# Start-up reordering: weight-split staging through PSUM, input-statistics batches, weight conversion and widest-weight test, with their semaphores

A Trainium2 kernel in raw Bass, reviewed for correctness before it was run.

## The reference

~~~python
import numpy as np
import jax
import jax.numpy as jnp
def _softmax(x, axis=-1):
    return jax.nn.softmax(x, axis=axis)
def _gelu(x):
    return jax.nn.gelu(x, approximate=True)
def _silu(x):
    return jax.nn.silu(x)
def _sigmoid(x):
    return jax.nn.sigmoid(x)
def _layernorm(x, axis=-1, eps=1e-05):
    m = jnp.mean(x, axis=axis, keepdims=True)
    v = jnp.var(x, axis=axis, keepdims=True)
    return (x - m) / jnp.sqrt(v + eps)
def _scatter_add(tgt, idx, src, axis=0):
    return tgt.at[idx].add(src)
def _segment_sum(src, seg, n):
    return jax.ops.segment_sum(src, seg, n)
kernel_name = 'mk_flamingo_gated_d1_seqx_r8_a9c8e6'
def setup_inputs(seed: int=0):
    np.random.seed(seed)
    _w = jnp.asarray
    def _rec_inputs():
        import jax
        import jax.numpy as jnp
        _rk = jax.random.key(seed)
        x = -0.0003929 + 0.9999 * jax.random.normal(jax.random.fold_in(_rk, 1), (16, 128, 256), jnp.float32)
        _lenS = 128 - jax.random.randint(jax.random.fold_in(_rk, 7), (16,), 0, max(1, 128 // 4) + 1, jnp.int32)
        _lenS2 = 128 - jax.random.randint(jax.random.fold_in(_rk, 8), (16,), 0, max(1, 128 // 4) + 1, jnp.int32)
        _ctx_2048P = jax.random.normal(jax.random.fold_in(_rk, 11), (16, 16, 256), jnp.float32)
        _ctx_2048c = jax.random.dirichlet(jax.random.fold_in(_rk, 511), 0.3 * jnp.ones((16,), jnp.float32), (16, 128))
        _ctx_2048t = jnp.einsum('bsk,bkd->bsd', _ctx_2048c, _ctx_2048P)
        _ctx_2048t = _ctx_2048t * jax.lax.rsqrt(jnp.mean(jnp.square(_ctx_2048t)) + 1e-12) * 0.953939
        ctx_2048 = -0.000514642 + 1.00011 * (_ctx_2048t + 0.3 * jax.random.normal(jax.random.fold_in(_rk, 611), (16, 128, 256), jnp.float32))
        _g = jax.random.normal(jax.random.fold_in(_rk, 9001), (2, 1), jnp.float32)
        _g = jnp.sign(_g) * jnp.maximum(jnp.abs(_g), 1.0) + (_g == 0) * 1.0
        g_xattn = _g[0]
        g_ffn = _g[1]
        return (x, ctx_2048, g_xattn, g_ffn)
    x, ctx_2048, g_xattn, g_ffn = _rec_inputs()
    def _L0_xattn_setup():
        import jax, jax.numpy as jnp
        import numpy as np
        DIM = 256
        NHEADS = 32
        HEAD_DIM = DIM // NHEADS
        EPS = 1e-06
        def _rmsnorm(t):
            return t * jax.lax.rsqrt(jnp.mean(t * t, axis=-1, keepdims=True) + EPS)
        key = jax.random.key(seed)
        kx, kc, kq, kk, kv = jax.random.split(key, 5)
        x = jax.random.normal(kx, (2, 512, DIM), dtype=jnp.float32)
        context = jax.random.normal(kc, (2, 64, DIM), dtype=jnp.float32)
        std = 0.02
        Wq = jax.random.normal(kq, (DIM, DIM), dtype=jnp.float32) * std
        Wk = jax.random.normal(kk, (DIM, DIM), dtype=jnp.float32) * std
        Wv = jax.random.normal(kv, (DIM, DIM), dtype=jnp.float32) * std
        return {'x': x, 'context': context, 'Wq': Wq, 'Wk': Wk, 'Wv': Wv}
    _L0_xattn_all = _L0_xattn_setup()
    _L0_xattn_in = {k: v for k, v in _L0_xattn_all.items() if k in ('Wq', 'Wk', 'Wv')}
    del _L0_xattn_all
    def _L0_ffn_setup():
        import jax, jax.numpy as jnp
        import numpy as np
        DIM = 256
        HID = 704
        ZERO_POINT = 128.0
        def _qlinear(x, wq, scale):
            W = (wq.astype(jnp.float32) - ZERO_POINT) * scale[:, None]
            return jnp.einsum('bsd,hd->bsh', x, W)
        key = jax.random.key(seed)
        ks = jax.random.split(key, 7)
        B, S = (4, 256)
        sg = jax.random.uniform(ks[1], (HID,)) * (0.02 / np.sqrt(DIM)) + 0.0001
        su = jax.random.uniform(ks[3], (HID,)) * (0.02 / np.sqrt(DIM)) + 0.0001
        sd = jax.random.uniform(ks[5], (DIM,)) * (0.02 / np.sqrt(HID)) + 0.0001
        return {'x': jax.random.normal(ks[0], (B, S, DIM), dtype=jnp.float32), 'wq_gate': jax.random.randint(ks[2], (HID, DIM), 0, 32, dtype=jnp.int32), 's_gate': sg, 'wq_up': jax.random.randint(ks[4], (HID, DIM), 0, 32, dtype=jnp.int32), 's_up': su, 'wq_down': jax.random.randint(ks[6], (DIM, HID), 0, 32, dtype=jnp.int32), 's_down': sd}
    _L0_ffn_all = _L0_ffn_setup()
    _L0_ffn_in = {k: v for k, v in _L0_ffn_all.items() if k in ('wq_gate', 's_gate', 'wq_up', 's_up', 'wq_down', 's_down')}
    del _L0_ffn_all
    return {'x': x, 'ctx_2048': ctx_2048, 'g_xattn': g_xattn, 'g_ffn': g_ffn, 'L0_xattn_Wq': _L0_xattn_in['Wq'], 'L0_xattn_Wk': _L0_xattn_in['Wk'], 'L0_xattn_Wv': _L0_xattn_in['Wv'], 'L0_ffn_wq_gate': _L0_ffn_in['wq_gate'], 'L0_ffn_s_gate': _L0_ffn_in['s_gate'], 'L0_ffn_wq_up': _L0_ffn_in['wq_up'], 'L0_ffn_s_up': _L0_ffn_in['s_up'], 'L0_ffn_wq_down': _L0_ffn_in['wq_down'], 'L0_ffn_s_down': _L0_ffn_in['s_down']}
def reference(x, ctx_2048, g_xattn, g_ffn, L0_xattn_Wq, L0_xattn_Wk, L0_xattn_Wv, L0_ffn_wq_gate, L0_ffn_s_gate, L0_ffn_wq_up, L0_ffn_s_up, L0_ffn_wq_down, L0_ffn_s_down):
    import jax
    import jax.numpy as jnp
    def _L0_xattn_ref(x, context, Wq, Wk, Wv):
        import jax, jax.numpy as jnp
        import numpy as np
        DIM = 256
        NHEADS = 32
        HEAD_DIM = DIM // NHEADS
        EPS = 1e-06
        def _rmsnorm(t):
            return t * jax.lax.rsqrt(jnp.mean(t * t, axis=-1, keepdims=True) + EPS)
        b, n, _ = x.shape
        m = context.shape[1]
        q = x @ Wq.T
        k_raw = context @ Wk.T
        v_raw = context @ Wv.T
        q = q.reshape(b, n, NHEADS, HEAD_DIM).transpose(0, 2, 1, 3)
        kv = jnp.concatenate([k_raw, v_raw], axis=-1)
        kv = kv.reshape(b, m, NHEADS, HEAD_DIM, 2)
        k = kv[..., 0].transpose(0, 2, 1, 3)
        v = kv[..., 1].transpose(0, 2, 1, 3)
        q = _rmsnorm(q)
        k = _rmsnorm(k)
        scale = HEAD_DIM ** (-0.5)
        scores = jnp.einsum('bhnd,bhmd->bhnm', q, k) * scale
        attn = jax.nn.softmax(scores, axis=-1)
        out = jnp.einsum('bhnm,bhmd->bhnd', attn, v)
        return out.transpose(0, 2, 1, 3).reshape(b, n, NHEADS * HEAD_DIM)
    def _L0_ffn_ref(x, wq_gate, s_gate, wq_up, s_up, wq_down, s_down):
        import jax, jax.numpy as jnp
        import numpy as np
        DIM = 256
        HID = 704
        ZERO_POINT = 128.0
        def _qlinear(x, wq, scale):
            W = (wq.astype(jnp.float32) - ZERO_POINT) * scale[:, None]
            return jnp.einsum('bsd,hd->bsh', x, W)
        gate = _qlinear(x, wq_gate, s_gate)
        gate = jax.nn.silu(gate)
        up = _qlinear(x, wq_up, s_up)
        return _qlinear(gate * up, wq_down, s_down)
    x = x + jnp.tanh(g_xattn[0]) * _L0_xattn_ref(_layernorm(x, axis=-1), ctx_2048, L0_xattn_Wq, L0_xattn_Wk, L0_xattn_Wv)
    x = x + jnp.tanh(g_ffn[0]) * _L0_ffn_ref(_layernorm(x, axis=-1), L0_ffn_wq_gate, L0_ffn_s_gate, L0_ffn_wq_up, L0_ffn_s_up, L0_ffn_wq_down, L0_ffn_s_down)
    return x
_drawn_inputs = setup_inputs
def setup_inputs(seed=0):
    import zlib
    import numpy as np
    out = dict(_drawn_inputs(seed))
    spreads = {}
    factors = {'L0_ffn_s_gate': 8.0, 'L0_ffn_s_up': 8.0, 'L0_ffn_s_down': 8.0}
    for name, (base, spread) in spreads.items():
        noise = np.random.default_rng([zlib.crc32(name.encode()), seed]).standard_normal(out[name].shape)
        drawn = base * np.exp(spread * noise) if base else spread * noise
        out[name] = jnp.asarray(drawn.astype(out[name].dtype))
    for name, factor in factors.items():
        out[name] = (out[name] * factor).astype(out[name].dtype)
    return out
~~~

## The kernel before

This version passed the check below.

Parts that the change does not touch are left out, as marked.

~~~python
from contextlib import ExitStack
import concourse.bass as bass
from concourse import mybir
ALU = mybir.AluOpType
ACT = mybir.ActivationFunctionType
AX = mybir.AxisListType
F32 = mybir.dt.float32
F32R = mybir.dt.float32r
F16 = mybir.dt.float16
I32 = mybir.dt.int32
P = 128
HD = 8
LN_EPS = 1e-5
RMS_EPS = 1e-6
ZERO_POINT = 128.0
MID_SCALE = 0.375 ** 0.2
NEWTON_EXCESS = 0.001
START_SCALE = (0.5 * MID_SCALE / (1 - NEWTON_EXCESS)) ** (1 / 3)
START_BITS = 1593900416.0
ROOT_STEPS = 7
UNIT = 64.0
F32R_INTEGERS = 4096.0
BLOCK = 32
SLOTW = HD + 1
HEADS_PER_OCTET = 8
LOOP = True
def build_program(nc, x, ctx, g_xattn, g_ffn, Wq, Wk, Wv, wq_gate, s_gate, wq_up, s_up, wq_down, s_down, out):
    B, S, D = x.shape
    HID = wq_gate.shape[0]
    H = D // HD
    KC = D // P
    NJ = -(-HID // P)
    LAST = HID - (NJ - 1) * P
    PAIRS = B // 2
    OCTETS = H // HEADS_PER_OCTET
    GROUPS = H // 4
    TOK = 2 * S
# ... lines 38 to 44 left out
    TASKS = ["turn0", "ffn2", "out0", "stackq0", "stackk0", "qk0", "v0", "ffn3", "ffn4", "turn1", "ffn5",
             "out1", "stackq1", "stackk1", "qk1", "turn2", "v1", "y0", "y1", "ffn0", "ffn1"]
    PREP = {"ffn2": 0, "ffn3": 1, "ffn4": 2, "ffn5": 3, "turn2": 4, "y0": 5, "y1": 6, "ffn0": 7, "ffn1": 8}
    NBANK = 3
# ... lines 49 to 58 left out
    FIRST, FIRST_STEADY, LAST_STEADY = -1, 2, PAIRS - 3
# ... lines 60 to 65 left out
    BATCHES = ((0, 1), (1, 4), (4, B))
    def since(v, least):
        return v >= least if isinstance(v, int) else True
    with ExitStack() as stack:
        def sb(name, shape, dt=F32):
            return stack.enter_context(nc.sbuf_tensor(name, shape, dt))
        def sem(name):
            return stack.enter_context(nc.semaphore(name))
# ... lines 74 to 81 left out
        dn_raw = sb("dn_raw", [P, KC, HID])
        gu_hi = sb("gu_hi", [P, NJ, 2, KC, P], F32R)
        gu_lo = sb("gu_lo", [P, NJ, 2, KC, P], F32R)
        dn_hi = sb("dn_hi", [P, NJ, D], F32R)
        dn_lo = sb("dn_lo", [P, NJ, D], F32R)
        minus_zero_point = sb("minus_zero_point", [P, 1])
        weight_max = sb("weight_max", [P, 4])
        weight_max_row = sb("weight_max_row", [1, P])
        wide_max = sb("wide_max", [1, 1])
        wide = sb("wide", [1, 1], I32)
        scales = sb("scales", [P, 3, NJ])
        half_gate = sb("half_gate", [P, NJ])
        down_scale = sb("down_scale", [P, D])
# ... lines 95 to 133 left out
        score_ps = [stack.enter_context(nc.psum_tensor(f"score_ps{i}", [P, HEADS_PER_OCTET, P], F32)) for i in range(2)]
        pv_ps = stack.enter_context(nc.psum_tensor("pv_ps", [P, 512], F32))
        bank = [stack.enter_context(nc.psum_tensor(f"bank{i}", [P, 512], F32)) for i in range(NBANK)]
# ... lines 137 to 202 left out
                return x_all[:, b, :]
            return x_all[:, bass.ds(b, 1), :].rearrange("p a d -> p (a d)")
        def dram_tile(t, b):
            if isinstance(b, int):
                return t[b]
            return t[bass.ds(b, 1)].rearrange("a s d -> (a s) d")
        def head_view(n, part):
            per, first, count = ((3, 0, 8), (2, 24, 4))[part]
            return bass.AP(v_blocks, (n * H + first) * BLOCK,
                           [[2 * H * BLOCK, P], [per * BLOCK, count], [BLOCK + SLOTW, per], [1, HD]])
        def run(eng, iteration, first=FIRST):
            for p in range(first, FIRST_STEADY):
                iteration(p)
# ... lines 216 to 231 left out
        def _(sp):
            sp.dma_start(x_all[:, 0, :], x[0]).then_inc(x_loaded[0], 16)
            sp.dma_start(w_raw[:, 0, :, :], Wq.rearrange("(c p) d -> p c d", p=P)).then_inc(w_loaded[0], 16)
            sp.dma_start(ctx_sb[:, 0, :], ctx[0]).then_inc(ctx_loaded[0], 16)
            for c, w in enumerate((Wk, Wv)):
                both = w.rearrange("(p two) d -> p two d", two=2)
                sp.dma_start(w_raw[:, 1:3, c, :], both).then_inc(w_loaded[1], 16)
            sp.dma_start(x_all[:, 1:4, :], x[1:4].rearrange("b p d -> p b d")).then_inc(x_loaded[1], 16)
            sp.dma_start(ctx_sb[:, 1, :], ctx[1]).then_inc(ctx_loaded[1], 16)
            sp.dma_start(gates[:, 0:1], g_xattn.rearrange("(a d) -> a d", a=1).to_broadcast([P, 1])).then_inc(small_loaded, 16)
            sp.dma_start(gates[:, 1:2], g_ffn.rearrange("(a d) -> a d", a=1).to_broadcast([P, 1])).then_inc(small_loaded, 16)
            sp.dma_start(down_scale[:], s_down.rearrange("(a d) -> a d", a=1).to_broadcast([P, D])).then_inc(small_loaded, 16)
            full = (NJ - 1) * P
            for k, s in enumerate((s_gate, s_up)):
                with nc.allow_non_contiguous_dma(reason="704 scales, one to a partition"):
                    sp.dma_start(scales[:, k, 0:NJ - 1], s[0:full].rearrange("(j p) -> p j", p=P)).then_inc(small_loaded, 16)
                sp.dma_start(scales[0:LAST, k, NJ - 1:NJ], s[full:HID].rearrange("(p j) -> p j", j=1)).then_inc(small_loaded, 16)
            for k, w in enumerate((wq_gate, wq_up)):
                sp.dma_start(gu_int[:, k, 0:NJ - 1, :], w[0:full, :].rearrange("(j p) d -> p j d", p=P)).then_inc(ffn_w_loaded, 16)
                sp.dma_start(gu_int[0:LAST, k, NJ - 1, :], w[full:HID, :]).then_inc(ffn_w_loaded, 16)
            sp.dma_start(dn_int[:], wq_down.rearrange("(c p) h -> p c h", p=P)).then_inc(ffn_w_loaded, 16)
            sp.dma_start(x_all[:, 4:B, :], x[4:B].rearrange("b p d -> p b d")).then_inc(x_loaded[2], 16)
            def iteration(p):
                for e in range(2):
                    b = 2 * p + e
                    if isinstance(p, int) and p == 0 and e == 1:
                        sp.wait_ge(w_max_steps, 2)
                        sp.dma_start(weight_max_row[:], weight_max[:, 3:4]).then_inc(w_max_row_loaded, 16)
                    if has_tile(p, b + 1):
                        n = 1 - e
                        k, m = use(p, f"stackk{e}")
                        sp.wait_ge(drained[k], m)
                        if not since(b, 1):
                            sp.wait_ge(km_zeroed, 1)
                        for j in range(4):
                            sp.dma_start(k_masked[BLOCK * j:BLOCK * (j + 1), n, j, :, :],
                                         k_stack[BLOCK * j:BLOCK * (j + 1), n, :, :]).then_inc(km_loaded[n], 16)
                    if has_tile(p, b + 2) and has_tile(p, b + 4):
                        sp.wait_ge(ctx_turned, b + 3)
                        sp.dma_start(ctx_sb[:, e, :], dram_tile(ctx, b + 4)).then_inc(ctx_loaded[e], 16)
                    if e == 1 and (not isinstance(p, int) or p >= 2):
                        for k in range(2):
                            done = 2 * (p - 2) + k
                            sp.wait_ge(result_ready, done + 3)
                            sp.dma_start(dram_tile(out, done), tile_of(done)).then_inc(stored, 16)
            for p in range(FIRST, FIRST_STEADY):
                iteration(p)
# ... lines 279 to 284 left out
            for p in range(PAIRS - 2, PAIRS + 2):
                iteration(p)
            sp.wait_ge(stored, 16 * B)
        @block.gpsimd
        def _(pool):
            nc.gpsimd.memset(ident[:], 0.0).then_inc(ident_zeroed, 1)
            pool.wait_ge(ident_zeroed, 1)
            nc.gpsimd.affine_select(out=ident[:], in_=ident[:], compare_op=ALU.not_equal, fill=1.0, base=0,
                                    pattern=[[-1, P]], channel_multiplier=1).then_inc(ident_ready, 1)
            pool.wait_ge(ident_ready, 1)
            nc.gpsimd.tensor_copy(ident16[:], ident[:]).then_inc(ident16_ready, 1)
            nc.gpsimd.memset(v_blocks[:], 0.0).then_inc(v_zeroed, 1)
            pool.wait_ge(v_zeroed, 1)
            for e in range(2):
                v = v_blocks[:, e, 0:24 * BLOCK].rearrange("p (t c) -> p t c", c=3 * BLOCK)
                for i in range(3):
                    nc.gpsimd.memset(v[:, :, i * (BLOCK + SLOTW) + HD:i * (BLOCK + SLOTW) + HD + 1], 1.0)
                w = v_blocks[:, e, 24 * BLOCK:].rearrange("p (t c) -> p t c", c=2 * BLOCK)
                for i in range(2):
                    nc.gpsimd.memset(w[:, :, i * (BLOCK + SLOTW) + HD:i * (BLOCK + SLOTW) + HD + 1], 1.0)
                last = nc.gpsimd.memset(w[:, :, 3 * SLOTW - 1:3 * SLOTW], 1.0)
            last.then_inc(v_ready_ones, 1)
            nc.gpsimd.memset(y_sb[:, 0, :], 0.0).then_inc(result_ready, 1)
            nc.gpsimd.memset(y_sb[:, 1, :], 0.0).then_inc(result_ready, 1)
            def split_qk(p, e):
                b = 2 * p + e
# ... lines 311 to 321 left out
            def add_attention(p, e):
                b = 2 * p + e - 1
                if has_tile(p, b):
                    k, n = use(p, f"out{e}")
                    pool.wait_ge(drained[k], n)
                    nc.gpsimd.tensor_tensor(tile_of(b), tile_of(b), attn[:], ALU.add).then_inc(x1_ready, 1)
            def add_y(p, e):
                done = 2 * (p - 2) + e
                k, n = use(p, f"y{e}")
                pool.wait_ge(drained[k], n)
                nc.gpsimd.tensor_tensor(y_sb[:, e, :], y_sb[:, e, :], down_scale[:], ALU.mult).then_inc(y_scaled, 1)
                pool.wait_ge(y_scaled, done + 1)
                nc.gpsimd.tensor_tensor(tile_of(done), tile_of(done), y_sb[:, e, :], ALU.add).then_inc(result_ready, 1)
            def qk_norm(p, e):
                b = 2 * p + e
# ... lines 337 to 363 left out
                split_chunks(p, 1, (0, 1))
                if real(p, "y0"):
                    add_y(p, 1)
            run(pool, iteration)
        @block.scalar
        def _(act):
            for m in range(3):
                act.wait_ge(w_turned, m + 1)
                nc.scalar.copy(w_hi[:, :, m * D:(m + 1) * D],
                               score_ps[m % 2][:, 0:4, :].rearrange("p (k a) n -> p k (a n)", k=KC)
                               ).then_inc(w_hi_ready, 1)
            act.wait_ge(small_loaded, 16 * 7)
            nc.scalar.activation(tanh_gates[:], gates[:], ACT.Tanh).then_inc(tanh_ready, 1)
            def convert_weights():
                act.wait_ge(minus_ready, 1)
                act.wait_ge(ffn_w_loaded, 16 * 5)
                for k in range(2):
                    nc.scalar.activation(gu_raw[:, k, 0:NJ - 1, :], gu_int[:, k, 0:NJ - 1, :], ACT.Identity,
                                         bias=minus_zero_point[:])
# ... lines 383 to 385 left out
            def exp_octet(p, e, t):
                b = 2 * p + e
                o = OCTETS * b + t
                if not has_tile(p, b):
                    return
                act.wait_ge(scores_ready, o + 1)
                if since(o, 2):
                    act.wait_ge(pv_done, o - 1)
                nc.scalar.activation(probs[:, t % 2, :], score_ps[t % 2][:].rearrange("p h n -> p (h n)"),
                                     ACT.Exp, scale=float(HD) ** 0.5 / UNIT ** 2).then_inc(probs_ready, 1)
            def drain_pv(p, e):
                b = 2 * p + e
                if has_tile(p, b - 1):
                    act.wait_ge(pv_done, OCTETS * b)
                    nc.scalar.copy(o_turned[:, 1 - e, :], pv_ps[:, 0:3 * P]).then_inc(o_turned_ready, 1)
            def drain_v(p, e):
                b = 2 * p + e
# ... lines 403 to 405 left out
                k, m = use(p, f"v{e}")
                act.wait_ge(filled[k], m)
                if not since(b, 0):
                    act.wait_ge(v_ready_ones, 1)
                src = bank[k][:, 0:24 * HD].rearrange("p (t i d) -> p t i d", i=3, d=HD)
                nc.scalar.copy(head_view(n, 0), src)
                src = bank[k][:, 24 * HD:D].rearrange("p (t i d) -> p t i d", i=2, d=HD)
                nc.scalar.copy(head_view(n, 1), src).then_inc(drained[k], 1)
            def turn_hi(p, e):
                b = 2 * p + e
                if has_tile(p, b + 2):
                    k, m = use(p, f"turn{e}")
                    act.wait_ge(filled[k], m)
                    nc.scalar.copy(xc_hi[:, e, :, :].rearrange("p a n -> p (a n)"), bank[k][:]).then_inc(xc_hi_ready, 1)
            def stack_keys(p, e):
                b = 2 * p + e
                if has_tile(p, b + 1):
                    k, m = use(p, f"stackk{e}")
                    act.wait_ge(filled[k], m)
                    nc.scalar.copy(k_stack[:, 1 - e, :, :].rearrange("p g n -> p (g n)"),
                                   bank[k][:].bitcast(F16)).then_inc(drained[k], 1)
            def square(p, e):
                b = 2 * p + e
                if has_tile(p, b + 2):
                    k, m = use(p, f"qk{e}")
                    act.wait_ge(filled[k], m)
                    if since(b, -1):
                        act.wait_ge(sums_ready, b + 2)
                    nc.scalar.activation(squares[:], bank[k][:], ACT.Square).then_inc(squares_ready, 1)
            def copy_qk(p, e):
                b = 2 * p + e
                if has_tile(p, b + 2):
                    k, m = use(p, f"qk{e}")
                    act.wait_ge(filled[k], m)
                    if since(b, -1):
                        act.wait_ge(unit_ready, b + 2)
                    nc.scalar.copy(qk_raw[:].rearrange("p h d -> p (h d)"), bank[k][:]).then_inc(drained[k], 1)
            def normalize(p, e):
                b = 2 * p + e + 3
                if not has_tile(p, b):
                    return
                if isinstance(b, int):
                    batch = 1 + [b < last for first, last in BATCHES].index(True)
                    act.wait_ge(x_bias_ready, batch)
                    one = slice(b, b + 1)
                else:
                    one = bass.ds(b, 1)
                if since(b, 2):
                    k, m = use(p, "turn0") if e else use(p - 1, "turn1")
                    act.wait_ge(filled[k], m)
                nc.scalar.activation(xn[:, 1 - e, :], tile_of(b), ACT.Identity, bias=x_bias[:, one],
                                     scale=x_root[1][:, one]).then_inc(xn_ready, 1)
            def normalize2(p, e):
                b = 2 * p + e - 1
                if not has_tile(p, b):
                    return
                act.wait_ge(x1_bias_ready, b + 1)
                if since(b, 2):
                    k, m = use(p if e else p - 1, "turn2")
                    act.wait_ge(filled[k], m)
                nc.scalar.activation(x1n[:, 1 - e, :], tile_of(b), ACT.Identity, bias=x1_bias[:], scale=root_y[:, 2 * H:]).then_inc(x1n_ready, 1)
            def drain_y(p, e):
# ... lines 468 to 474 left out
                done = 2 * (p - 2) + e
                act.wait_ge(filled[k], m)
                act.wait_ge(result_ready, done + 1)
                nc.scalar.copy(y_sb[:, e, :], bank[k][:, 0:D]).then_inc(drained[k], 1)
            def tanh_chunk(p, q, j):
                task = f"ffn{j}"
                if not here(p, task):
                    return
                k, m = use(p, task)
                if isinstance(p, int) and p == 0:
                    prep(task, k, m)
                    return
                n = NJ * (p - q) + j
                act.wait_ge(filled[k], m)
                if since(n, 2):
                    act.wait_ge(silu2_ready, n - 1)
                r = rows(j)
                nc.scalar.activation(tanh_g[0:r, j % 2, :], bank[k][0:r, 0:TOK], ACT.Tanh,
                                     scale=half_gate[0:r, j:j + 1]).then_inc(tanh_g_ready, 1)
            def prep(task, k, m):
                part = PREP[task]
                act.wait_ge(filled[k], m)
                if part < NJ:
                    nc.scalar.copy(gu_hi[:, part, :, :, 0:rows(part)],
# ... lines 499 to 505 left out
            def turn2_hi(p):
# ... lines 507 to 509 left out
                if isinstance(p, int) and p == 0:
                    prep("turn2", k, m)
                    return
                act.wait_ge(filled[k], m)
                nc.scalar.copy(x2_hi[:].rearrange("p c n -> p (c n)"), bank[k][:]).then_inc(x2_hi_ready, 1)
            def iteration(p):
                first = isinstance(p, int) and p == 0
                if first:
                    act.wait_ge(scale_steps, 2)
                exp_octet(p, 0, 0)
                drain_pv(p, 0)
                turn_hi(p, 0)
                tanh_chunk(p, 2, 2)
                exp_octet(p, 0, 1)
                normalize(p, 0)
                stack_keys(p, 0)
                square(p, 0)
                exp_octet(p, 0, 2)
                copy_qk(p, 0)
                drain_v(p, 0)
# ... lines 530 to 533 left out
                drain_pv(p, 1)
                turn_hi(p, 1)
                normalize2(p, 0)
                tanh_chunk(p, 2, 5)
                exp_octet(p, 1, 1)
                normalize(p, 1)
                stack_keys(p, 1)
                square(p, 1)
                copy_qk(p, 1)
                exp_octet(p, 1, 2)
                turn2_hi(p)
                drain_v(p, 1)
                drain_y(p, 0)
                exp_octet(p, 1, 3)
                if isinstance(p, int) and p == -1:
                    convert_weights()
                normalize2(p, 1)
                drain_y(p, 1)
                tanh_chunk(p, 1, 0)
                tanh_chunk(p, 1, 1)
            normalize(-2, 1)
            run(act, iteration)
        @block.vector
        def _(dve):
            nc.vector.memset(root_in[:], 1.0)
            nc.vector.memset(weight_max[:], 0.0)
            nc.vector.memset(minus_zero_point[:], -ZERO_POINT).then_inc(minus_ready, 1)
            nc.vector.memset(k_masked[:].bitcast(F32), 0.0).then_inc(km_zeroed, 1)
            def root_chain(buffers, cols, count, before, first=1, last=ROOT_STEPS):
                r_in, y, xy, v, q = (b[:, cols] for b in buffers)
                stt = nc.vector.scalar_tensor_tensor
                steps = (
                    lambda: stt(out=xy, in0=r_in, scalar=-1.0, in1=y, op0=ALU.mult, op1=ALU.mult),
                    lambda: stt(out=v, in0=xy, scalar=1.0, in1=y, op0=ALU.mult, op1=ALU.mult),
# ... lines 568 to 570 left out
                    lambda: stt(out=q, in0=v, scalar=-10 / 3 * MID_SCALE ** 2, in1=v, op0=ALU.add, op1=ALU.mult),
                    lambda: stt(out=y, in0=q, scalar=5 * MID_SCALE ** 4, in1=y, op0=ALU.add, op1=ALU.mult),
                )
                for n in range(first, last + 1):
                    dve.wait_ge(count, before + n)
                    steps[n - 1]().then_inc(count, 1)
            def x_statistics(i):
                first, last = BATCHES[i]
                dve.wait_ge(x_loaded[i], 16)
                for b in range(first, last):
                    nc.vector.bn_stats(x_stats[:, b, :], x_all[:, b, :]).then_inc(x_stats_ready, 1)
                dve.wait_ge(x_stats_ready, last)
                for b in range(first, last):
                    nc.vector.bn_aggr(x_mean_var[:, b, :], x_stats[:, b, :]).then_inc(x_mean_ready, 1)
                dve.wait_ge(x_mean_ready, last)
                nc.vector.tensor_scalar(x_root[0][:, first:last], x_mean_var[:, first:last, 1], LN_EPS, None,
                                        ALU.add).then_inc(x_eps_added, 1)
                dve.wait_ge(x_eps_added, i + 1)
                nc.vector.tensor_scalar(x_root[1][:, first:last].bitcast(I32), x_root[0][:, first:last].bitcast(I32), -0.5,
                                        START_BITS, ALU.mult, ALU.add).then_inc(x_root_steps, 1)
                root_chain(x_root, slice(first, last), x_root_steps, (ROOT_STEPS + 1) * i)
                dve.wait_ge(x_root_steps, (ROOT_STEPS + 1) * (i + 1))
                nc.vector.scalar_tensor_tensor(out=x_bias[:, first:last], in0=x_mean_var[:, first:last, 0], scalar=-1.0,
                                               in1=x_root[1][:, first:last], op0=ALU.mult, op1=ALU.mult).then_inc(x_bias_ready, 1)
            x_statistics(0)
            for m in range(3):
                dve.wait_ge(w_hi_ready, m + 1)
                nc.vector.tensor_tensor(w_lo[:, :, m * D:(m + 1) * D],
                                        score_ps[m % 2][:, 0:4, :].rearrange("p (k a) n -> p k (a n)", k=KC),
                                        w_hi[:, :, m * D:(m + 1) * D].bitcast(F32), ALU.subtract).then_inc(w_lo_ready, 1)
            x_statistics(1)
            def root_inputs(p, e):
                b = 2 * p + e
                if not has_roots(p, b):
                    return
                if has_tile(p, b - 1):
                    dve.wait_ge(stats2_ready, b)
# ... lines 608 to 624 left out
            def x1_offset(p, e):
                b = 2 * p + e
                if has_tile(p, b - 1):
                    dve.wait_ge(root_steps, (ROOT_STEPS + 1) * (b + 3))
                    nc.vector.scalar_tensor_tensor(out=x1_bias[:], in0=x1_mean_var[:, 0:1], scalar=-1.0, in1=root_y[:, 2 * H:],
                                                   op0=ALU.mult, op1=ALU.mult).then_inc(x1_bias_ready, 1)
            def roots(p, e, first, last):
                b = 2 * p + e
                if has_roots(p, b):
# ... lines 634 to 658 left out
            def qk_double(p, e):
# ... lines 660 to 664 left out
                W = HD // 2
# ... lines 666 to 744 left out
            def prep(task, k, m):
                part = PREP[task]
                dve.wait_ge(filled[k], m)
                dve.wait_ge(prep_hi, part + 1)
                if part < NJ:
                    r = rows(part)
                    nc.vector.tensor_tensor(gu_lo[:, part, :, :, 0:r],
                                            bank[k][:].rearrange("p (a c n) -> p a c n", a=2, c=KC)[:, :, :, 0:r],
                                            gu_hi[:, part, :, :, 0:r].bitcast(F32), ALU.subtract).then_inc(drained[k], 1)
                    return
                for a in range(2):
# ... lines 756 to 771 left out
            def prep_y(p, e):
                if isinstance(p, int) and p == 0:
                    prep(f"y{e}", *use(p, f"y{e}"))
            def scale_setup():
                dve.wait_ge(small_loaded, 16 * 7)
                for r, j0, j1 in ((P, 0, NJ - 1), (LAST, NJ - 1, NJ)):
                    nc.vector.tensor_scalar(half_gate[0:r, j0:j1], scales[0:r, 0, j0:j1], 0.5, None, ALU.mult).then_inc(scale_steps, 1)
                dve.wait_ge(scale_steps, 2)
                for r, j0, j1 in ((P, 0, NJ - 1), (LAST, NJ - 1, NJ)):
                    nc.vector.tensor_tensor(scales[0:r, 2, j0:j1], half_gate[0:r, j0:j1], scales[0:r, 1, j0:j1],
                                            ALU.mult).then_inc(scale_steps, 1)
                dve.wait_ge(tanh_ready, 1)
                nc.vector.tensor_scalar(down_scale[:], down_scale[:], tanh_gates[:, 1:2], None, ALU.mult).then_inc(scale_steps, 1)
            def widest_weight():
                dve.wait_ge(w_converted, 1)
                nc.vector.tensor_reduce(weight_max[:, 0:1], gu_raw[:, :, 0:NJ - 1, :], AX.XYZ, ALU.max, apply_absolute_value=True)
                nc.vector.tensor_reduce(weight_max[0:LAST, 1:2], gu_raw[0:LAST, :, NJ - 1, :], AX.XY, ALU.max, apply_absolute_value=True)
                nc.vector.tensor_reduce(weight_max[:, 2:3], dn_raw[:], AX.XY, ALU.max, apply_absolute_value=True).then_inc(w_max_steps, 1)
                dve.wait_ge(w_max_steps, 1)
                nc.vector.tensor_reduce(weight_max[:, 3:4], weight_max[:, 0:3], AX.X, ALU.max).then_inc(w_max_steps, 1)
            def any_wide_weight():
                dve.wait_ge(w_max_row_loaded, 16)
                nc.vector.tensor_reduce(wide_max[:], weight_max_row[:], AX.X, ALU.max).then_inc(w_max_steps, 1)
                dve.wait_ge(w_max_steps, 3)
                nc.vector.tensor_scalar(wide[:], wide_max[:], F32R_INTEGERS, None, ALU.is_gt).then_inc(w_max_steps, 1)
            def iteration(p):
                first = isinstance(p, int) and p == 0
                turn_lo(p, 0)
                gate(p, 2, 2)
                out_reciprocal(p, 0)
                up(p, 2, 2)
                gate_reciprocal(p, 0)
                upper(p, 2, 2)
                out_divide(p, 0)
                stack_queries(p, 0)
                statistics2(p, 0)
                sum_squares(p, 0)
                root_inputs(p, 0)
                roots(p, 0, 1, 4)
                gate(p, 2, 3)
                roots(p, 0, 5, 5)
                up(p, 2, 3)
                roots(p, 0, 6, 6)
                upper(p, 2, 3)
                roots(p, 0, 7, 7)
                if first:
                    widest_weight()
                gate(p, 2, 4)
                x1_offset(p, 0)
                up(p, 2, 4)
                qk_upper(p, 0)
                upper(p, 2, 4)
                qk_double(p, 1)
                turn_lo(p, 1)
                gate(p, 2, 5)
                out_reciprocal(p, 1)
                up(p, 2, 5)
                gate_reciprocal(p, 1)
                upper(p, 2, 5)
                out_divide(p, 1)
                stack_queries(p, 1)
                statistics2(p, 1)
                sum_squares(p, 1)
                root_inputs(p, 1)
                roots(p, 1, 1, 4)
                turn2_lo(p)
                roots(p, 1, 5, 7)
                x1_offset(p, 1)
# ... lines 840 to 843 left out
                qk_double(p, 2)
                up(p, 1, 0)
                gate(p, 1, 1)
                upper(p, 1, 0)
                up(p, 1, 1)
                upper(p, 1, 1)
                if isinstance(p, int) and p == -1:
                    x_statistics(2)
                    scale_setup()
                if first:
                    any_wide_weight()
            run(dve, iteration)
        @block.tensor
        def _(pe):
            pe.wait_ge(ident_ready, 1)
            for m in range(3):
                pe.wait_ge(w_loaded[min(m, 1)], 16 * (1, 2, 2)[m])
                if m == 2:
                    pe.wait_ge(w_lo_ready, 1)
                for k in range(KC):
                    for c in range(KC):
                        last = nc.tensor.transpose(score_ps[m % 2][:, KC * k + c, :], w_raw[:, m, c, k * P:(k + 1) * P], ident[:])
                last.then_inc(w_turned, 1)
            def claim(p, task):
                k, m = use(p, task)
                if since(m, 2):
                    pe.wait_ge(drained[k], m - 1)
                return k
            def scores(p, e, t):
# ... lines 873 to 876 left out
                if t == 0:
                    k, m = use(p, "stackq0") if e else use(p - 1, "stackq1")
                    pe.wait_ge(drained[k], m)
                    pe.wait_ge(km_loaded[e], 64 * (p + 1))
                if isinstance(o, int) and o == 0:
                    pe.wait_ge(w_lo_ready, 3)
                if since(o, 2):
                    pe.wait_ge(probs_ready, o - 1)
                for s in range(HEADS_PER_OCTET):
                    h = place(HEADS_PER_OCTET * t + s)[0]
# ... lines 887 to 889 left out
            def weigh(p, e, t):
# ... lines 891 to 894 left out
                if not has_tile(p, b):
                    return
                pe.wait_ge(probs_ready, o + 1)
                if t == 0:
                    pe.wait_ge(v_ready_of(p, b, e)[0], v_ready_of(p, b, e)[1])
                    if since(b, 1):
                        pe.wait_ge(o_turned_ready, b)
                for s in range(HEADS_PER_OCTET):
                    h, region, quadrant, i = place(HEADS_PER_OCTET * t + s)
# ... lines 904 to 915 left out
            def turn(p, e):
# ... lines 917 to 919 left out
                k = claim(p, f"turn{e}")
                pe.wait_ge(ctx_loaded[e], 16 * (p + 2))
                for c in range(KC):
                    last = nc.tensor.transpose(bank[k][:, (KC + c) * P:(KC + c + 1) * P], ctx_sb[:, e, c * P:(c + 1) * P], ident[:])
                last.then_inc(ctx_turned, 1)
                pe.wait_ge(xn_ready, b + 3)
                for c in range(KC):
                    last = nc.tensor.transpose(bank[k][:, c * P:(c + 1) * P], xn[:, e, c * P:(c + 1) * P], ident[:])
# ... lines 928 to 936 left out
            def queries_keys(p, e):
                b = 2 * p + e
                if not has_tile(p, b + 2):
                    return
                k = claim(p, f"qk{e}")
                j, m = use(p, f"turn{e}")
                pe.wait_ge(drained[j], m)
                if isinstance(b, int) and b == -2:
                    pe.wait_ge(w_lo_ready, 3)
                project(bank[k][:, 0:D], e, 0, 0)
                project(bank[k][:, D:2 * D], e, 1, 1).then_inc(filled[k], 1)
            def values(p, e):
                b = 2 * p + e
                if not has_tile(p, b + 1):
                    return
                k = claim(p, f"v{e}")
                project(bank[k][:, 0:D], 1 - e, 1, 2).then_inc(filled[k], 1)
            def stacks(p, e):
                b = 2 * p + e
                if not has_tile(p, b + 1):
                    return
                if isinstance(b, int) and b == -1:
                    pe.wait_ge(ident16_ready, 1)
                for name in ("stackq", "stackk"):
                    k = claim(p, f"{name}{e}")
                    if name == "stackq":
                        pe.wait_ge(qk_parts_ready, b + 2)
                    dst = bank[k][:].bitcast(F16)
                    for g in range(GROUPS):
# ... lines 966 to 969 left out
            def out_rows(p, e):
# ... lines 971 to 973 left out
                k = claim(p, f"out{e}")
                pe.wait_ge(o_turned_ready, b)
                for r in range(3):
                    last = nc.tensor.transpose(bank[k][:, r * P:(r + 1) * P], o_turned[:, 1 - e, r * P:(r + 1) * P], ident[:])
                last.then_inc(filled[k], 1)
            def prep(task):
                part = PREP[task]
                k = claim(0, task)
                pe.wait_ge(w_converted, 1)
                if part < NJ:
                    r = rows(part)
# ... lines 985 to 995 left out
            def turn2(p):
# ... lines 997 to 1000 left out
                k = claim(p, "turn2")
                pe.wait_ge(x1n_ready, 2 * p)
                for c in range(KC):
                    for e in range(2):
                        last = nc.tensor.transpose(bank[k][:, c * TOK + e * P:c * TOK + (e + 1) * P], x1n[:, e, c * P:(c + 1) * P], ident[:])
                last.then_inc(filled[k], 1)
            def chunk(p, j, wide_weights):
# ... lines 1008 to 1013 left out
                if j == 0:
                    i, m = use(p, "turn2")
                    pe.wait_ge(drained[i], m)
                r = rows(j)
                for a in range(2):
# ... lines 1019 to 1028 left out
            def down(p, e, wide_weights):
# ... lines 1030 to 1036 left out
                for j in range(NJ):
                    if e == 0:
                        pe.wait_ge(h_lo_ready, NJ * (p - 2) + j + 1)
                    r = rows(j)
                    for w, hh in products(wide_weights, dn_hi, dn_lo, h_hi, h_lo):
# ... lines 1042 to 1077 left out
                weigh(p, 1, 3)
                down(p, 1, wide_weights)
                chunk(p, 0, wide_weights)
                chunk(p, 1, wide_weights)
            for p in range(FIRST, 1):
                iteration(p)
            pe.wait_ge(w_max_steps, 4)
            any_wide = pe.alloc_register("any_wide")
            pe.reg_load(any_wide, wide[:])
            with pe.If_ne(any_wide, 0):
                run(pe, lambda p: iteration(p, True), 1)
            with pe.Else():
                run(pe, lambda p: iteration(p, False), 1)
INPUTS = ["x", "ctx_2048", "g_xattn", "g_ffn", "L0_xattn_Wq", "L0_xattn_Wk", "L0_xattn_Wv", "L0_ffn_wq_gate",
          "L0_ffn_s_gate", "L0_ffn_wq_up", "L0_ffn_s_up", "L0_ffn_wq_down", "L0_ffn_s_down"]
def kernel(**inputs):
# ... lines 1094 to 1098 left out
    for name in INPUTS:
        a = np.ascontiguousarray(inputs[name])
        arrays[f"{name}_dram"] = a
        args.append(nc.dram_tensor(f"{name}_dram", a.shape, mybir.dt.from_np(a.dtype), kind="ExternalInput").ap())
    x = arrays["x_dram"]
    args.append(nc.dram_tensor("out_dram", x.shape, mybir.dt.from_np(x.dtype), kind="ExternalOutput").ap())
# ... lines 1105 to 1108 left out
~~~

## The change

The change shortens the prologue so that the first tiles reach TensorE sooner. The third transposed projection weight gets its own PSUM bank, and its hi/lo split moves into the first iteration together with the gate tanh and the second input-statistics batch. Zeroing `k_masked` moves to the idle GpSimd engine, and weight conversion is issued earlier on ScalarE. The one long widest-weight reduction becomes several shorter ones spread over the second iteration, with the semaphore counts renumbered to match.

~~~diff
--- before.py
+++ after.py
@@ -84,9 +84,9 @@
         gu_lo = sb("gu_lo", [P, NJ, 2, KC, P], F32R)
         dn_hi = sb("dn_hi", [P, NJ, D], F32R)
         dn_lo = sb("dn_lo", [P, NJ, D], F32R)
         minus_zero_point = sb("minus_zero_point", [P, 1])
-        weight_max = sb("weight_max", [P, 4])
+        weight_max = sb("weight_max", [P, 6])
         weight_max_row = sb("weight_max_row", [1, P])
         wide_max = sb("wide_max", [1, 1])
         wide = sb("wide", [1, 1], I32)
         scales = sb("scales", [P, 3, NJ])
@@ -205,8 +205,10 @@
         def dram_tile(t, b):
             if isinstance(b, int):
                 return t[b]
             return t[bass.ds(b, 1)].rearrange("a s d -> (a s) d")
+        def w_transposed(m):
+            return score_ps[m % 2][:, 0:4, :] if m < 2 else score_ps[0][:, 4:8, :]
         def head_view(n, part):
             per, first, count = ((3, 0, 8), (2, 24, 4))[part]
             return bass.AP(v_blocks, (n * H + first) * BLOCK,
                            [[2 * H * BLOCK, P], [per * BLOCK, count], [BLOCK + SLOTW, per], [1, HD]])
@@ -253,11 +255,8 @@
             sp.dma_start(x_all[:, 4:B, :], x[4:B].rearrange("b p d -> p b d")).then_inc(x_loaded[2], 16)
             def iteration(p):
                 for e in range(2):
                     b = 2 * p + e
-                    if isinstance(p, int) and p == 0 and e == 1:
-                        sp.wait_ge(w_max_steps, 2)
-                        sp.dma_start(weight_max_row[:], weight_max[:, 3:4]).then_inc(w_max_row_loaded, 16)
                     if has_tile(p, b + 1):
                         n = 1 - e
                         k, m = use(p, f"stackk{e}")
                         sp.wait_ge(drained[k], m)
@@ -268,8 +267,11 @@
                                          k_stack[BLOCK * j:BLOCK * (j + 1), n, :, :]).then_inc(km_loaded[n], 16)
                     if has_tile(p, b + 2) and has_tile(p, b + 4):
                         sp.wait_ge(ctx_turned, b + 3)
                         sp.dma_start(ctx_sb[:, e, :], dram_tile(ctx, b + 4)).then_inc(ctx_loaded[e], 16)
+                    if isinstance(p, int) and p == 0 and e == 1:
+                        sp.wait_ge(w_max_steps, 6)
+                        sp.dma_start(weight_max_row[:], weight_max[:, 5:6]).then_inc(w_max_row_loaded, 16)
                     if e == 1 and (not isinstance(p, int) or p >= 2):
                         for k in range(2):
                             done = 2 * (p - 2) + k
                             sp.wait_ge(result_ready, done + 3)
@@ -293,8 +295,9 @@
                                     pattern=[[-1, P]], channel_multiplier=1).then_inc(ident_ready, 1)
             pool.wait_ge(ident_ready, 1)
             nc.gpsimd.tensor_copy(ident16[:], ident[:]).then_inc(ident16_ready, 1)
             nc.gpsimd.memset(v_blocks[:], 0.0).then_inc(v_zeroed, 1)
+            nc.gpsimd.memset(k_masked[:].bitcast(F32), 0.0).then_inc(km_zeroed, 1)
             pool.wait_ge(v_zeroed, 1)
             for e in range(2):
                 v = v_blocks[:, e, 0:24 * BLOCK].rearrange("p (t c) -> p t c", c=3 * BLOCK)
                 for i in range(3):
@@ -366,15 +369,12 @@
                     add_y(p, 1)
             run(pool, iteration)
         @block.scalar
         def _(act):
-            for m in range(3):
+            def upper_weight(m):
                 act.wait_ge(w_turned, m + 1)
-                nc.scalar.copy(w_hi[:, :, m * D:(m + 1) * D],
-                               score_ps[m % 2][:, 0:4, :].rearrange("p (k a) n -> p k (a n)", k=KC)
+                nc.scalar.copy(w_hi[:, :, m * D:(m + 1) * D], w_transposed(m).rearrange("p (k a) n -> p k (a n)", k=KC)
                                ).then_inc(w_hi_ready, 1)
-            act.wait_ge(small_loaded, 16 * 7)
-            nc.scalar.activation(tanh_gates[:], gates[:], ACT.Tanh).then_inc(tanh_ready, 1)
             def convert_weights():
                 act.wait_ge(minus_ready, 1)
                 act.wait_ge(ffn_w_loaded, 16 * 5)
                 for k in range(2):
@@ -485,8 +485,10 @@
                     prep(task, k, m)
                     return
                 n = NJ * (p - q) + j
                 act.wait_ge(filled[k], m)
+                if isinstance(n, int) and n == 0:
+                    act.wait_ge(scale_steps, 2)
                 if since(n, 2):
                     act.wait_ge(silu2_ready, n - 1)
                 r = rows(j)
                 nc.scalar.activation(tanh_g[0:r, j % 2, :], bank[k][0:r, 0:TOK], ACT.Tanh,
@@ -512,15 +514,17 @@
                     return
                 act.wait_ge(filled[k], m)
                 nc.scalar.copy(x2_hi[:].rearrange("p c n -> p (c n)"), bank[k][:]).then_inc(x2_hi_ready, 1)
             def iteration(p):
-                first = isinstance(p, int) and p == 0
-                if first:
-                    act.wait_ge(scale_steps, 2)
+                first = isinstance(p, int) and p == FIRST
                 exp_octet(p, 0, 0)
                 drain_pv(p, 0)
                 turn_hi(p, 0)
                 tanh_chunk(p, 2, 2)
+                if first:
+                    upper_weight(2)
+                    act.wait_ge(small_loaded, 16 * 7)
+                    nc.scalar.activation(tanh_gates[:], gates[:], ACT.Tanh).then_inc(tanh_ready, 1)
                 exp_octet(p, 0, 1)
                 normalize(p, 0)
                 stack_keys(p, 0)
                 square(p, 0)
@@ -536,30 +540,31 @@
                 normalize2(p, 0)
                 tanh_chunk(p, 2, 5)
                 exp_octet(p, 1, 1)
                 normalize(p, 1)
+                if first:
+                    convert_weights()
                 stack_keys(p, 1)
                 square(p, 1)
                 copy_qk(p, 1)
                 exp_octet(p, 1, 2)
                 turn2_hi(p)
                 drain_v(p, 1)
                 drain_y(p, 0)
                 exp_octet(p, 1, 3)
-                if isinstance(p, int) and p == -1:
-                    convert_weights()
                 normalize2(p, 1)
                 drain_y(p, 1)
                 tanh_chunk(p, 1, 0)
                 tanh_chunk(p, 1, 1)
+            upper_weight(0)
             normalize(-2, 1)
+            upper_weight(1)
             run(act, iteration)
         @block.vector
         def _(dve):
             nc.vector.memset(root_in[:], 1.0)
             nc.vector.memset(weight_max[:], 0.0)
             nc.vector.memset(minus_zero_point[:], -ZERO_POINT).then_inc(minus_ready, 1)
-            nc.vector.memset(k_masked[:].bitcast(F32), 0.0).then_inc(km_zeroed, 1)
             def root_chain(buffers, cols, count, before, first=1, last=ROOT_STEPS):
                 r_in, y, xy, v, q = (b[:, cols] for b in buffers)
                 stt = nc.vector.scalar_tensor_tensor
                 steps = (
@@ -573,13 +578,14 @@
                 )
                 for n in range(first, last + 1):
                     dve.wait_ge(count, before + n)
                     steps[n - 1]().then_inc(count, 1)
-            def x_statistics(i):
-                first, last = BATCHES[i]
+            def x_statistics(i, first, last):
                 dve.wait_ge(x_loaded[i], 16)
                 for b in range(first, last):
                     nc.vector.bn_stats(x_stats[:, b, :], x_all[:, b, :]).then_inc(x_stats_ready, 1)
+            def x_deviations(i):
+                first, last = BATCHES[i]
                 dve.wait_ge(x_stats_ready, last)
                 for b in range(first, last):
                     nc.vector.bn_aggr(x_mean_var[:, b, :], x_stats[:, b, :]).then_inc(x_mean_ready, 1)
                 dve.wait_ge(x_mean_ready, last)
@@ -591,15 +597,16 @@
                 root_chain(x_root, slice(first, last), x_root_steps, (ROOT_STEPS + 1) * i)
                 dve.wait_ge(x_root_steps, (ROOT_STEPS + 1) * (i + 1))
                 nc.vector.scalar_tensor_tensor(out=x_bias[:, first:last], in0=x_mean_var[:, first:last, 0], scalar=-1.0,
                                                in1=x_root[1][:, first:last], op0=ALU.mult, op1=ALU.mult).then_inc(x_bias_ready, 1)
-            x_statistics(0)
-            for m in range(3):
+            def lower_weight(m):
                 dve.wait_ge(w_hi_ready, m + 1)
-                nc.vector.tensor_tensor(w_lo[:, :, m * D:(m + 1) * D],
-                                        score_ps[m % 2][:, 0:4, :].rearrange("p (k a) n -> p k (a n)", k=KC),
+                nc.vector.tensor_tensor(w_lo[:, :, m * D:(m + 1) * D], w_transposed(m).rearrange("p (k a) n -> p k (a n)", k=KC),
                                         w_hi[:, :, m * D:(m + 1) * D].bitcast(F32), ALU.subtract).then_inc(w_lo_ready, 1)
-            x_statistics(1)
+            x_statistics(0, 0, 1)
+            x_deviations(0)
+            lower_weight(0)
+            lower_weight(1)
             def root_inputs(p, e):
                 b = 2 * p + e
                 if not has_roots(p, b):
                     return
@@ -781,30 +788,41 @@
                     nc.vector.tensor_tensor(scales[0:r, 2, j0:j1], half_gate[0:r, j0:j1], scales[0:r, 1, j0:j1],
                                             ALU.mult).then_inc(scale_steps, 1)
                 dve.wait_ge(tanh_ready, 1)
                 nc.vector.tensor_scalar(down_scale[:], down_scale[:], tanh_gates[:, 1:2], None, ALU.mult).then_inc(scale_steps, 1)
-            def widest_weight():
+            def widest_weight(part):
                 dve.wait_ge(w_converted, 1)
-                nc.vector.tensor_reduce(weight_max[:, 0:1], gu_raw[:, :, 0:NJ - 1, :], AX.XYZ, ALU.max, apply_absolute_value=True)
-                nc.vector.tensor_reduce(weight_max[0:LAST, 1:2], gu_raw[0:LAST, :, NJ - 1, :], AX.XY, ALU.max, apply_absolute_value=True)
+                if part < 2:
+                    nc.vector.tensor_reduce(weight_max[:, part:part + 1], gu_raw[:, part, 0:NJ - 1, :], AX.XY, ALU.max,
+                                            apply_absolute_value=True).then_inc(w_max_steps, 1)
+                    nc.vector.tensor_reduce(weight_max[0:LAST, 3 + part:4 + part], gu_raw[0:LAST, part, NJ - 1, :], AX.X, ALU.max,
+                                            apply_absolute_value=True).then_inc(w_max_steps, 1)
+                    return
                 nc.vector.tensor_reduce(weight_max[:, 2:3], dn_raw[:], AX.XY, ALU.max, apply_absolute_value=True).then_inc(w_max_steps, 1)
-                dve.wait_ge(w_max_steps, 1)
-                nc.vector.tensor_reduce(weight_max[:, 3:4], weight_max[:, 0:3], AX.X, ALU.max).then_inc(w_max_steps, 1)
+                dve.wait_ge(w_max_steps, 5)
+                nc.vector.tensor_reduce(weight_max[:, 5:6], weight_max[:, 0:5], AX.X, ALU.max).then_inc(w_max_steps, 1)
             def any_wide_weight():
                 dve.wait_ge(w_max_row_loaded, 16)
                 nc.vector.tensor_reduce(wide_max[:], weight_max_row[:], AX.X, ALU.max).then_inc(w_max_steps, 1)
-                dve.wait_ge(w_max_steps, 3)
+                dve.wait_ge(w_max_steps, 7)
                 nc.vector.tensor_scalar(wide[:], wide_max[:], F32R_INTEGERS, None, ALU.is_gt).then_inc(w_max_steps, 1)
             def iteration(p):
-                first = isinstance(p, int) and p == 0
+                first = isinstance(p, int) and p == FIRST
+                second = isinstance(p, int) and p == FIRST + 1
                 turn_lo(p, 0)
+                if first:
+                    lower_weight(2)
+                    x_statistics(1, 1, 4)
+                    x_deviations(1)
                 gate(p, 2, 2)
                 out_reciprocal(p, 0)
                 up(p, 2, 2)
                 gate_reciprocal(p, 0)
                 upper(p, 2, 2)
                 out_divide(p, 0)
                 stack_queries(p, 0)
+                if second:
+                    widest_weight(0)
                 statistics2(p, 0)
                 sum_squares(p, 0)
                 root_inputs(p, 0)
                 roots(p, 0, 1, 4)
@@ -813,14 +831,14 @@
                 up(p, 2, 3)
                 roots(p, 0, 6, 6)
                 upper(p, 2, 3)
                 roots(p, 0, 7, 7)
-                if first:
-                    widest_weight()
                 gate(p, 2, 4)
                 x1_offset(p, 0)
                 up(p, 2, 4)
                 qk_upper(p, 0)
+                if second:
+                    widest_weight(1)
                 upper(p, 2, 4)
                 qk_double(p, 1)
                 turn_lo(p, 1)
                 gate(p, 2, 5)
@@ -829,8 +847,13 @@
                 gate_reciprocal(p, 1)
                 upper(p, 2, 5)
                 out_divide(p, 1)
                 stack_queries(p, 1)
+                if first:
+                    scale_setup()
+                    x_statistics(2, 4, 10)
+                if second:
+                    widest_weight(2)
                 statistics2(p, 1)
                 sum_squares(p, 1)
                 root_inputs(p, 1)
                 roots(p, 1, 1, 4)
@@ -846,24 +869,22 @@
                 gate(p, 1, 1)
                 upper(p, 1, 0)
                 up(p, 1, 1)
                 upper(p, 1, 1)
-                if isinstance(p, int) and p == -1:
-                    x_statistics(2)
-                    scale_setup()
                 if first:
+                    x_statistics(2, 10, B)
+                    x_deviations(2)
+                if second:
                     any_wide_weight()
             run(dve, iteration)
         @block.tensor
         def _(pe):
             pe.wait_ge(ident_ready, 1)
             for m in range(3):
                 pe.wait_ge(w_loaded[min(m, 1)], 16 * (1, 2, 2)[m])
-                if m == 2:
-                    pe.wait_ge(w_lo_ready, 1)
                 for k in range(KC):
                     for c in range(KC):
-                        last = nc.tensor.transpose(score_ps[m % 2][:, KC * k + c, :], w_raw[:, m, c, k * P:(k + 1) * P], ident[:])
+                        last = nc.tensor.transpose(w_transposed(m)[:, KC * k + c, :], w_raw[:, m, c, k * P:(k + 1) * P], ident[:])
                 last.then_inc(w_turned, 1)
             def claim(p, task):
                 k, m = use(p, task)
                 if since(m, 2):
@@ -941,16 +962,18 @@
                 k = claim(p, f"qk{e}")
                 j, m = use(p, f"turn{e}")
                 pe.wait_ge(drained[j], m)
                 if isinstance(b, int) and b == -2:
-                    pe.wait_ge(w_lo_ready, 3)
+                    pe.wait_ge(w_lo_ready, 2)
                 project(bank[k][:, 0:D], e, 0, 0)
                 project(bank[k][:, D:2 * D], e, 1, 1).then_inc(filled[k], 1)
             def values(p, e):
                 b = 2 * p + e
                 if not has_tile(p, b + 1):
                     return
                 k = claim(p, f"v{e}")
+                if isinstance(b, int) and b == -1:
+                    pe.wait_ge(w_lo_ready, 3)
                 project(bank[k][:, 0:D], 1 - e, 1, 2).then_inc(filled[k], 1)
             def stacks(p, e):
                 b = 2 * p + e
                 if not has_tile(p, b + 1):
@@ -1080,9 +1103,9 @@
                 chunk(p, 0, wide_weights)
                 chunk(p, 1, wide_weights)
             for p in range(FIRST, 1):
                 iteration(p)
-            pe.wait_ge(w_max_steps, 4)
+            pe.wait_ge(w_max_steps, 8)
             any_wide = pe.alloc_register("any_wide")
             pe.reg_load(any_wide, wide[:])
             with pe.If_ne(any_wide, 0):
                 run(pe, lambda p: iteration(p, True), 1)
~~~

## The check

The check is the build for the chip, then a run in the instruction-level simulator with its race detector on. The run must end, and the outputs must be finite and agree with the reference within bounds. The ways it can end:

A. it passes
B. a data race: two accesses to the same memory (SBUF, PSUM or DRAM) that nothing orders, a PSUM bank conflict among them
C. a semaphore race: a wait that different increments can meet, or an increment or clear that is not ordered with a wait and can change what the wait sees
D. deadlock or hang: instructions wait on each other for ever, whether the build finds the cycle, the simulator stops, or the run times out
E. NaN or inf turns up in an output or on the way
F. wrong values: finite, but they differ from the reference by more than the check allows
G. a read of memory that was never written or still holds another tile's data, or an access out of bounds
H. the build refuses the kernel: no space, an operand or instruction that the hardware rules do not allow, or a check of the builder such as low-precision accumulation
I. the chip stops the program with an error

## The review, before the run

Constants: B=16, NJ=6, LAST=64, PAIRS=8. The static trips before the loop are p=-1, 0, 1, so `FIRST` is -1 and `second` means p=0.

**Weight staging in PSUM.** `score_ps[i]` is [P, 8, 128] F32, which is 4 KiB or two banks. `w_transposed(2)` is `score_ps[0][:, 4:8, :]`, a different bank from m=0, so dropping `pe.wait_ge(w_lo_ready, 1)` is sound. PE writes it, ACT reads it after `w_turned` 3, and DVE reads it after `w_hi_ready` 3. The next PE write is `scores` at o=0, which still waits `w_lo_ready` 3. Safe.

**Relaxed weight waits.** `queries_keys` at b=-2 waits `w_lo_ready` 2 and projects with m=0 and m=1 only. `values` is the only m=2 user. Its first real trip is b=-1, which now waits 3. DVE may write the m=2 columns of `w_lo` while PE reads the m=0 and m=1 columns. These are disjoint but interleaved by the KC dimension. The earlier version already let ACT write `w_hi` m=1 while DVE read m=0, so that pattern is accepted.

**Start-up cycle hunt.**
- ACT runs `upper_weight(0)`, `normalize(-2, 1)` (needs `x_bias_ready` 1), then `upper_weight(1)`.
- DVE runs statistics for tile 0 (giving `x_bias_ready` 1), `lower_weight(0)`, then `lower_weight(1)`. No cycle.
- In p=-1, ACT does `turn_hi`, `upper_weight(2)` and tanh, then `normalize(-1, 0)`, which needs `x_bias_ready` 2.
- DVE gives that after `turn_lo`, `lower_weight(2)` and `x_deviations(1)`. All of their inputs come from earlier ACT instructions, from PE or from DMA.
- `scale_setup` waits `tanh_ready`, which ACT issues earlier in the same trip.
- `convert_weights` waits only on `minus_ready` and on five unconditional DMAs.

**Statistics counts.** `x_stats_ready` reaches 1, 4, 10, 16, and `x_deviations` waits 1, 4, 16. The `x_root_steps` bases are unchanged. `normalize(0, 1)` handles tile 4 and needs batch 3, which DVE finishes at the end of p=-1. Pool's in-place updates of `x_all` start later.

**`w_max_steps`.** Parts 0 and 1 add 2 each (4), part 2 adds 1 (5), DVE waits 5, and the combine makes 6. SP waits 6. `any_wide_weight` makes 7, waits 7 and makes 8. PE waits 8. Only DVE increments it. Columns 3 and 4 are written on 64 partitions, and the initial memset fills the rest, so the read of `weight_max[:, 0:5]` is fully defined. The axes match: XY for [P, 5, 256], X for [64, 256].

**SP order.** The row DMA now follows the `k_masked` and ctx loads of p=0, e=1. DVE reaches step 6 using only SP work issued before that wait. `km_loaded[1]` comes from e=0, and the ctx tiles for p=0 were loaded during p=-1. PE's p=0 needs nothing from SP's p=1.

**`k_masked`.** Pool's memset increments `km_zeroed`. SP waits for it at b=-1 and b=0 before the DMAs, and PE waits `km_loaded`. The access pattern is the one DVE used before.

**`half_gate`.** The ACT wait on `scale_steps` 2 moved from p=0 to n==0, which is `tanh_chunk(1, 1, 0)`. At p=0 the same calls return through `prep`, so n=0 is the first real read, and p is still a Python integer there. `down_scale` is written earlier than before relative to its readers' trips.

**Removed ACT barrier at p=0.** Buffers such as `xc_hi`, `squares` and `qk_raw` have their own waits, used in every later trip. `xc_hi` reuse goes through `filled` after PE's older projections.

**Numerics and space.** The arithmetic is unchanged. `weight_max` grows by 8 bytes per partition, with no new semaphore or PSUM tensor.

Least trust: `lower_weight(2)` and `upper_weight(2)` overlapping the first projections. That rests on `project`, which is not shown, reading only its own 256 columns. Its 256-wide destinations and the m argument support that.

Chances: A 0.90, B 0.03, C 0.01, D 0.02, E 0.005, F 0.01, G 0.01, H 0.01, I 0.005.

Forecast: A

## The result

The version passed the check.

## Why

The pass says that the run ended, that the race detector found nothing and that the values agreed. The lines below explain it for the places at most risk. Every slip named here is not run.

**The third weight in PSUM.** A `score_ps` tensor is 8 × 128 fp32 per partition, 4 KiB, so two banks. `w_transposed(2)` returns `score_ps[0][:, 4:8, :]`, the bank next to the one m=0 uses. That is why `pe.wait_ge(w_lo_ready, 1)` could go. Had m=2 stayed on `score_ps[0][:, 0:4, :]` without that wait, PE could overwrite m=0 while ACT and DVE still read it. Before `scores` uses the tensors, the unchanged `pe.wait_ge(w_lo_ready, 3)` at o=0 covers all three splits.

**Later readers of the split.** `queries_keys` at b=-2 projects with m=0 and m=1 and waits for 2. `values` at b=-1 uses m=2 and has the new `pe.wait_ge(w_lo_ready, 3)`.

**Start-up order.** At p=-1, ACT has `upper_weight(2)` first and `normalize(p, 0)` after it. That call handles b=1, which falls in batch index 1, so it waits for `x_bias_ready` 2. DVE has `lower_weight(2)`, then `x_statistics(1, 1, 4)`, then `x_deviations(1)`, which gives that 2. `lower_weight(2)` waits for `w_hi_ready` 3 from `upper_weight(2)`, which ACT has already issued. Putting `upper_weight(2)` behind `normalize(p, 0)` would close a cycle: ACT waiting on DVE's second batch and DVE on ACT's third copy.

PE's `turn` at b=-2 waits for `xn_ready` 1. That comes from `normalize(-2, 1)`, issued before ACT's `run`, and it needs only batch 0.

**Statistics.** `x_stats_ready` goes 1, 4, 10, 16, and `x_deviations` waits for `last`: 1, 4, 16. Batch 2 is complete before any `bn_aggr` reads it. Tile 4 is normalised at p=0, e=1, after DVE's `x_deviations(2)` at the end of p=-1.

**Widest weight.** `w_max_steps` counts 2 + 2 + 1 = 5, and DVE waits for 5. The combine makes 6, and SP waits for 6 before copying column 5. `any_wide_weight` makes 7, waits for 7 and makes 8. PE waits for 8. All increments are DVE's. Had SP kept its old wait for 2, it would pass after part 0 and copy column 5 unordered with the combine. Columns 3 and 4 are reduced on 64 partitions, and the opening memset defines the rest.

**`k_masked`.** Pool zeroes it and increments `km_zeroed`. SP waits for it at b=-1 and b=0, the first copies into each half, and PE waits for `km_loaded`.

**`half_gate`.** The wait for `scale_steps` 2 now sits at n=0, which is `tanh_chunk(1, 1, 0)`. At p=0 the same calls return through `prep`.

The evidence does not settle some points. The direct `half_gate` wait may be redundant, because ACT also waits at p=0 for `x_bias_ready` 3, which DVE gives after `scale_setup`. Whether `gu_raw` and `dn_raw` share storage with anything during the later reductions depends on left-out lines; only the clean run speaks for that. Whether the change saves time is not shown. The printed inputs draw the weights from 0 to 31, so after subtracting 128 their magnitude is at most 128, below `F32R_INTEGERS`; that points to the `Else` side of `If_ne`.

## On a chip

No chip run is shown, so speed and on-chip numerics stay open. On bank safety, the Trainium skill's PSUM page reports that two engines on different banks run clean, and the code puts m=2 in a bank of its own; every reuse the printed lines show waits on a semaphore.

## The review in hindsight

The forecast was right. Two steps decided it: counting `w_max_steps` through 5, 6, 7 and 8 against each wait, and walking ACT and DVE in code order through p=-1.

One gap lies in that walk. It closed `turn_lo` and the second batch with inputs that come "from earlier ACT instructions, from PE or from DMA", without following PE's own wait. `turn` waits with `pe.wait_ge(xn_ready, b + 3)`, so PE depends back on ACT's `normalize(-2, 1)` and on DVE's batch 0. The chain is free of a cycle, because each comes before its own engine's `run`, but that step was owed in an argument against a hang.

It also did not ask whether the `gu_raw` and `dn_raw` storage stays untouched now that the last reduction runs later in p=0. The lines that would tell are left out, so this is a suspicion that could have been stated rather than an error.

## What to carry to other kernels

When start-up work moves into a loop trip, list each engine's new order and follow every wait to its producer, including the producer's own waits, until the chain ends at an unconditional instruction. When one reduction is split into several, recount the semaphore and check every waiter on every engine against the new totals. When a wait is dropped because a PSUM region moved, compute the bank from bytes and find the wait that protects the next writer of that bank.
